# Four-layer image network: attention, frequency mixer, attention, group-normalised attention, with residuals

A Trainium2 kernel in raw Bass, and a series of changes to it. Each change is traced through the code, then its result is given.

The kernel runs 8 images through four layers as a software pipeline: `JOBS` lists one job per layer and image, with an empty entry before the last layer, and in each slot every engine works on jobs of different ages. PE does the matmuls and transposes, the scalar engine takes exponentials and copies PSUM to SBUF, the vector engine evacuates PSUM, computes statistics and adds residuals, and Pool scales probabilities and normalises. All PSUM is one tensor, `banks`, whose 8 banks serve several purposes in turn, and many SBUF buffers are doubled by `half(job)`. Counting semaphores order the engines, most waits naming the count that the needed job's producer or the buffer's last reader gives. After the slot loops, separate code finishes the last jobs of layer 3.

## The inputs

The reference program's inputs, by name, type and shape:

~~~text
x: float32 [8, 16, 16, 128]
L0_conv_Wq: float32 [128, 16]
L0_conv_bq: float32 [16]
L0_conv_Wk: float32 [128, 16]
L0_conv_bk: float32 [16]
L0_conv_Wv: float32 [128, 128]
L0_conv_bv: float32 [128]
L0_conv_gamma: float32 [1]
L1_conv_w1: float32 [2, 8, 16, 16]
L1_conv_b1: float32 [2, 8, 16]
L1_conv_w2: float32 [2, 8, 16, 16]
L1_conv_b2: float32 [2, 8, 16]
L2_conv_Wq: float32 [128, 16]
L2_conv_bq: float32 [16]
L2_conv_Wk: float32 [128, 16]
L2_conv_bk: float32 [16]
L2_conv_Wv: float32 [128, 128]
L2_conv_bv: float32 [128]
L2_conv_gamma: float32 [1]
L3_conv_gn_gamma: float32 [128]
L3_conv_gn_beta: float32 [128]
L3_conv_wq: float32 [128, 128]
L3_conv_bq: float32 [128]
L3_conv_wk: float32 [128, 128]
L3_conv_bk: float32 [128]
L3_conv_wv: float32 [128, 128]
L3_conv_bv: float32 [128]
L3_conv_wo: float32 [128, 128]
L3_conv_bo: float32 [128]
~~~

## The kernel

This version passes the check below. Parts that the changes do not touch are left out, as marked.

~~~python
from collections import namedtuple
from contextlib import ExitStack
import numpy as np
import concourse.bass as bass
from concourse import mybir
BATCH, HEIGHT, WIDTH, C = 8, 16, 16, 128
TOKENS = HEIGHT * WIDTH
TILE = 128
TILES = TOKENS // TILE
LAYERS = 4
MIXER, NORMED = 1, 3
CQ = C // 8
CV = C + 1
BLOCKS, BS = 8, 16
GROUPS = 32
SHRINK = 0.01
WARM_UP = 3
EPS = 1e-6
SCALE3 = 1.0 / float(np.sqrt(np.float32(C)))
FMAX = 3.0e38
ROWS = [[0, 8, 1, 2, 3, 13, 14, 15], [4, 5, 6, 7, 9, 10, 11, 12]]
XT_LOADS = [(0, 1), (1, 2), (2, 4), (4, BATCH)]
X_LOADS = [(0, 2), (2, BATCH)]
FIXED = 4
HALF = (TILE // 2 + FIXED // 2, TILE // 2)
SUMS = sum(HALF)
FREQ = 2 * SUMS
# ... lines 28 to 67 left out
CONSTANTS = ["cas", "forward", "backward", "mask", "half_average"]
CONSTANT_WIDTHS = [C, FREQ, TILES * TILE, C, C]
Job = namedtuple("Job", "layer image")
JOBS = [Job(layer, image) for layer in range(LAYERS) for image in range(BATCH)]
JOBS.insert(NORMED * BATCH, None)
SLOTS = len(JOBS) + 1
LAST = JOBS[-1]
def job_at(slot, back):
    return JOBS[slot - back] if 0 <= slot - back < len(JOBS) else None
def attends(job):
    return job is not None and job.layer != MIXER
def mixes(job):
    return job is not None and job.layer == MIXER
def scales(job):
    return attends(job) and job.layer > MIXER
def is_plain(job):
    return attends(job) and job.layer != NORMED
def by_age(now, plain, normed):
    if is_plain(job_at(now, plain)):
        return job_at(now, plain)
    last = job_at(now, normed)
    return last if last is not None and last.layer == NORMED else None
def plain_pair(job):
    return is_plain(job) and job.image % PAIR == 0
def nth(job):
    before = job.layer - (job.layer > MIXER)
    return (0 if mixes(job) else before * BATCH) + job.image + 1
PREPARED = {5: ["mixer0", "mixer1"], 7: ["mixer2", "mixer3"], 19: ["weights3", "values3"],
            21: ["bias3"]}
PAIR = 2
def completed_pair(job):
    if job is None or job.layer != NORMED - 1 or job.image % PAIR != PAIR - 1:
        return None
    return job.image // PAIR
HC = C // 2
HC = C // 2
GROUP = 32
GROUPED = C // GROUP
COLUMNS = ["b1k", "b1n", "b2k", "b2n", "gn_gamma", "gn_beta", "bq3", "bv3",
           "gamma0", "gamma2", "bq0", "bk0", "bq2", "bk2"]
def prepared_until(slot):
    return sum(len(names) for now, names in PREPARED.items() if now <= slot)
def build(nc, x_rows_d, x_t_d, ident_columns_d, constants_d, plain_d, values0_d, values_d,
          blocks_d, layer3_d, out):
    fp32 = mybir.dt.float32
    ALU = mybir.AluOpType
    ACT = mybir.ActivationFunctionType
    ctx = ExitStack()
    with ctx:
        def sb(name, shape):
            return ctx.enter_context(nc.sbuf_tensor(name, shape, fp32))
        def sem(name):
            return ctx.enter_context(nc.semaphore(name))
# ... lines 121 to 182 left out
        banks = ctx.enter_context(nc.psum_tensor("banks", [128, 8, 512], fp32))
        def half(job):
            return job.image % 2
        QUARTER_BANKS = [0, 1, 6, 7]
# ... lines 187 to 199 left out
        def prepared_strip(k):
            return banks[:, 2, k * TOKENS:k * TOKENS + C + 3]
        def mean_bank(pair):
            return banks[:, 3 if pair < 2 else 6, 0:PAIR]
        def variance_bank(pair):
            return banks[:, 2 if pair == 0 else 7, 0:PAIR]
        def g_bank(job):
            return banks[:, 7 if job.image == 0 else 4, 0:TOKENS]
        def y_bank(job):
            return banks[:, half(job), 0:TOKENS]
        def result_bank(job):
            return banks[:, 4 if job.image >= BATCH - PAIR else 6 + half(job), :]
        next_to_last_turned_bank, next_to_last_mixed_bank = banks[:, 6, :], banks[:, 3, 0:TOKENS]
        def last_turned_bank(tile):
            return banks[:, 5 if tile else 7, 0:TOKENS].rearrange("p (m t) -> p m t", m=TILES)
        def last_mixed_bank(tile):
            return banks[:, 0 if tile else 2, 0:TILE]
        ident_loaded = sem("ident_loaded")
        plain_loaded = sem("plain_loaded")
        values0_loaded = sem("values0_loaded")
        values_loaded = sem("values_loaded")
        blocks_loaded = sem("blocks_loaded")
        constants_loaded = sem("constants_loaded")
        layer3_loaded = sem("layer3_loaded")
        xt_loaded = [sem(f"xt_loaded{k}") for k in range(len(XT_LOADS))]
        x_loaded = [sem(f"x_loaded{k}") for k in range(len(X_LOADS))]
        stored = sem("stored")
        next_to_last_copied, next_to_last_mixed = sem("next_to_last_copied"), sem(
            "next_to_last_mixed")
        last_scaled, last_turned_psum = sem("last_scaled"), sem("last_turned_psum")
        last_turned_ready, last_mixed = sem("last_turned_ready"), sem("last_mixed")
        last_done = sem("last_done")
        warm_up_ready = sem("warm_up_ready")
        strip_psum, strip_taken = sem("strip_psum"), sem("strip_taken")
        weights_ready = {n: sem(f"weights_ready{n}") for n in (0, 2, 3)}
# ... lines 235 to 273 left out
        def strided(t, start, step, length):
            at = t[:, start:start + 1]
            return bass.AP(at.tensor, at.offset, [list(at.ap[0]), [step, 2], [1, length]])
        def flat(t):
            return t.rearrange("p t k -> p (t k)")
        def halves(columns):
            return columns.rearrange("p (a b) -> p a b", a=2)
# ... lines 281 to 285 left out
        def load_x(engine, k):
            begin, end = X_LOADS[k]
            at = TILES * C
            engine.dma_start(rows[:, begin:end].rearrange("p b t c -> p (b t c)"),
                             x_rows_d[:, begin * at:end * at]).then_inc(x_loaded[k], 16)
# ... lines 291 to 307 left out
        def _(pool):
# ... lines 309 to 379 left out
            def activate_other(job):
# ... lines 381 to 384 left out
                for side in range(2):
                    own = slice(side * HC, (side + 1) * HC)
                    pool.tensor_scalar(
                        halves(hidden[HC:C, half(job), side]),
                        strided(first[own, half(job)], SUMS, -SUMS, SUMS),
                        column["b1n"][own], 0.0, ALU.add, ALU.max).then_inc(other_act_ready, 1)
            def normalize(job):
                i = job.image
# ... lines 393 to 395 left out
                pool.tensor_scalar(normed[:, i % 4, :], stream[:, i, :], gn_scale[:, i:i + 1],
                                   gn_shift[:, i:i + 1], ALU.mult, ALU.add).then_inc(
                                       normed_ready, 1)
            def slot(now):
                this, ahead, weighed = job_at(now, 0), job_at(now, -1), by_age(now, 2, 1)
                scale_pair = completed_pair(job_at(now, 6))
                spread_pair = completed_pair(job_at(now, 5))
                if ahead is not None and ahead.layer == NORMED:
                    normalize(ahead)
                if spread_pair is not None:
                    channel_spreads(spread_pair)
                if scale_pair is not None:
                    norm_scales(scale_pair)
                if scales(weighed) and weighed != LAST:
                    scale_probs(weighed)
                if mixes(this):
                    activate_other(this)
            pool.memset(minus_half[:, :], -0.5).then_inc(pool_constants, 1)
            attention_rows()
            mixer_matrices()
            pool.wait_ge(pool_constants, 1)
            for now in range(SLOTS):
                slot(now)
        @block.tensor
        def _(pe):
            def small_products(b, wq_t, bk_wk_t, bq, bq_rows):
                bk, wk_t = bk_wk_t[:, 0:1], bk_wk_t[:, 1:C + 1]
                nc.tensor.matmul(b[:, 0:C + 1], wq_t, bk_wk_t, start=True, stop=True)
                nc.tensor.matmul(b[:, C + 1:C + 2], wk_t, bq, start=True, stop=True)
                return nc.tensor.matmul(b[:, C + 2:C + 3], bq_rows, bk, start=True, stop=True)
            def prepare(name, k):
                b = prepared_strip(k)
# ... lines 428 to 447 left out
                else:
                    nc.tensor.matmul(b[:, 0:C], b2_t, i_plus_b[:, :], start=True, stop=False)
                    nc.tensor.matmul(b[:, 0:C], ident, a2, start=False, stop=True)
                    mm = nc.tensor.matmul(b[:, C:C + 1], i_plus_b[:, :], column["b2k"],
                                          start=True, stop=True)
                mm.then_inc(strip_psum, 1)
            def project_u(job):
                wait_channels_first(pe, job)
                pe.wait_ge(u_ready, nth(job) - 1)
                if job.image == 0:
                    pe.wait_ge(group_var_ready, 1)
                    pe.wait_ge(weights_ready[NORMED], 1)
                nc.tensor.matmul(u_bank, uw[:, 0:C], channels_first(job), start=True,
# ... lines 461 to 506 left out
            def energies(job):
                pe.wait_ge(u_ready, nth(job))
                if job.image == 0:
                    pe.wait_ge(negated_ready, (nth(job) - 1) * TILES)
                for tile in range(TILES):
                    mm = nc.tensor.matmul(
                        energy_bank(job)[:, tile * TOKENS:(tile + 1) * TOKENS],
                        u[:, half(job), tile, :], channels_first(job), start=True, stop=True)
                mm.then_inc(energy_psum, 1)
# ... lines 516 to 530 left out
            def transpose_probs(job):
                if job == JOBS[0]:
                    pe.wait_ge(ident_loaded, 16)
                if nth(job) > 1:
                    pe.wait_ge(probs_t_ready, nth(job) - 1)
                ready = scaled_ready if scales(job) else probs_ready
                before = (nth(job) - 1 - (BATCH if scales(job) else 0)) * TILES
                for tile in range(TILES):
                    pe.wait_ge(ready, before + tile + 1)
                    for m in range(TILES):
                        at = m * TOKENS + tile * TILE
                        mm = nc.tensor.transpose(
                            probs_t_bank[:, at:at + TILE],
                            probs[:, half(job), tile, m * TILE:(m + 1) * TILE], ident)
                mm.then_inc(probs_t_psum, 1)
            def mix_values(job):
                pe.wait_ge(probs_t_ready, nth(job))
                pe.wait_ge(v_ready, nth(job))
                n, i = job
                if i > 0:
                    pe.wait_ge(layer_done[n], i)
                elif n == NORMED:
                    pe.wait_ge(layer_done[n - 1], BATCH)
                elif n == MIXER + 1:
                    pe.wait_ge(layer_done[MIXER], BATCH)
                values_of = v[:, i]
                if n == 0:
                    for tile in range(TILES):
                        for m in range(TILES):
                            mm = nc.tensor.matmul(
                                mixed_bank[:, tile * C:(tile + 1) * C],
                                probs_t[:, half(job), m, tile * TILE:(tile + 1) * TILE],
                                values_of[:, m, 0:C], start=(m == 0), stop=(m == TILES - 1))
                else:
                    for m in range(TILES):
                        mm = nc.tensor.matmul(mixed_bank, values_of[:, m, 0:C],
                                              probs_t[:, half(job), m, :],
                                              start=(m == 0), stop=(m == TILES - 1))
                mm.then_inc(mixed_psum, 1)
            def transpose_last(tile):
                if tile > 0:
                    pe.wait_ge(probs_t_ready, nth(LAST) - 2)
                pe.wait_ge(last_scaled, tile + 1)
                for m in range(TILES):
                    mm = nc.tensor.transpose(
                        last_turned_bank(tile)[:, m],
                        probs[:, half(LAST), tile, m * TILE:(m + 1) * TILE], ident)
                mm.then_inc(last_turned_psum, 1)
            def transpose_next_to_last():
                job = JOBS[-2]
                pe.wait_ge(turned_ready, BATCH)
                pe.wait_ge(group_var_ready, BATCH // PAIR)
                pe.wait_ge(scaled_ready, (nth(job) - BATCH) * TILES)
                for tile in range(TILES):
                    for m in range(TILES):
                        at = m * TOKENS + tile * TILE
                        mm = nc.tensor.transpose(
                            next_to_last_turned_bank[:, at:at + TILE],
                            probs[:, half(job), tile, m * TILE:(m + 1) * TILE], ident)
                mm.then_inc(probs_t_psum, 1)
            def mix_next_to_last():
                job = JOBS[-2]
                pe.wait_ge(next_to_last_copied, 1)
                pe.wait_ge(v_ready, nth(LAST))
                for m in range(TILES):
                    mm = nc.tensor.matmul(next_to_last_mixed_bank, v[:, job.image, m, 0:C],
                                          probs_t[:, half(job), m, :],
                                          start=(m == 0), stop=(m == TILES - 1))
                mm.then_inc(next_to_last_mixed, 1)
            def mix_last(tile):
                pe.wait_ge(last_turned_ready, tile + 1)
                pe.wait_ge(u_ready, nth(LAST))
                pe.wait_ge(v_ready, nth(LAST))
                for m in range(TILES):
                    mm = nc.tensor.matmul(
                        last_mixed_bank(tile), v[:, LAST.image, m, 0:C],
                        probs_t[:, half(LAST), m, tile * TILE:(tile + 1) * TILE],
                        start=(m == 0), stop=(m == TILES - 1))
                mm.then_inc(last_mixed, 1)
            def forward_tokens(job):
                i = job.image
                pe.wait_ge(layer_done[0], i + 1)
                if i == 0:
                    pe.wait_ge(constants_loaded, 16)
                    pe.wait_ge(u_ready, BATCH)
                    pe.wait_ge(strip_taken, prepared_until(BATCH))
                sums_and_differences = halves(z_bank)
                at = 0
                for tile in range(TILES):
                    pairs = HALF[tile]
                    mm = nc.tensor.matmul(sums_and_differences[:, :, at:at + pairs],
                                          rows[:, i, tile, :],
                                          halves(views["forward"][:, 2 * at:2 * (at + pairs)]),
                                          start=True, stop=True)
                    at += pairs
                mm.then_inc(z_psum, 1)
            def first_product(job):
                i = job.image
                pe.wait_ge(z_ready, i + 1)
                if i == 0:
                    pe.wait_ge(mixer_ready, 2)
                    pe.wait_ge(v_ready, BATCH)
                else:
                    pe.wait_ge(first_ready, i)
                b = w_bank
                nc.tensor.matmul(b[:, 0:SUMS], mixer[:, 0], z[:, half(job), 0:SUMS],
                                 start=True, stop=True)
                nc.tensor.matmul(b[:, SUMS:FREQ], mixer[:, 1], z[:, half(job), SUMS:FREQ],
                                 start=True, stop=True).then_inc(w_psum, 1)
            def second_product(job):
                i = job.image
                pe.wait_ge(act_ready, (i + 1) * 2)
                pe.wait_ge(other_act_ready, (i + 1) * 2)
                if i == 0:
                    pe.wait_ge(mixer_ready, 6)
                if i < 2:
                    pe.wait_ge(negated_ready, BATCH * TILES)
                else:
                    pe.wait_ge(y_ready, i - 1)
                skip = FIXED // 2
                for tile, (at, step) in enumerate(((0, SUMS + skip), (HALF[0], SUMS))):
                    for side in range(2):
                        o = y_bank(job)[side * HC:(side + 1) * HC, tile * TILE:(tile + 1) * TILE]
                        mm = nc.tensor.matmul(
                            halves(o), second[:, side],
                            strided(hidden[:, half(job), side], at, step, TILE // 2),
                            start=True, stop=True)
                mm.then_inc(y_psum, 1)
            def backward_channels(job):
                i = job.image
                pe.wait_ge(y_ready, i + 1)
                if i == 0:
                    pe.wait_ge(negated_ready, BATCH * TILES)
                elif i == 1:
                    pe.wait_ge(layer_done[0], BATCH)
                else:
                    pe.wait_ge(g_ready, i)
                if i == BATCH - 1:
                    pe.wait_ge(layer_done[MIXER], i)
                for tile in range(TILES):
                    mm = nc.tensor.matmul(g_bank(job)[:, tile * C:(tile + 1) * C],
                                          y[:, half(job), tile * TILE:(tile + 1) * TILE],
                                          views["cas"], start=True, stop=True)
                mm.then_inc(g_psum, 1)
            def turn(job):
                i = job.image
                if i >= BATCH - PAIR:
                    pe.wait_ge(g_ready, i + 1)
                if i < 2:
                    pe.wait_ge(negated_ready, BATCH * TILES)
                    pe.wait_ge(g_ready, 1)
                else:
                    pe.wait_ge(layer_done[MIXER], i - 1)
                for tile in range(TILES):
                    at = TOKENS + tile * TILE
                    nc.tensor.transpose(result_bank(job)[:, at:at + TILE], rows[:, i, tile, :],
                                        ident)
            def backward_tokens(job):
                i = job.image
                pe.wait_ge(g_ready, i + 1)
                for tile in range(TILES):
                    mm = nc.tensor.matmul(result_bank(job)[:, tile * TILE:(tile + 1) * TILE],
                                          g[:, half(job), tile, :],
                                          views["backward"][:, tile * TILE:(tile + 1) * TILE],
                                          start=True, stop=True)
                mm.then_inc(back_psum, 1)
            def group_means(pair):
                pe.wait_ge(mean_sum_ready, pair + 1)
                if pair < 2:
                    pe.wait_ge(v_ready, (BATCH + BATCH - PAIR) + pair * PAIR)
                elif pair > 2:
                    pe.wait_ge(group_mean_ready, pair)
                nc.tensor.matmul(mean_bank(pair), views["half_average"],
                                 mean_sum[:, pair * PAIR:(pair + 1) * PAIR],
                                 start=True, stop=True).then_inc(group_mean_psum, 1)
            def group_variances(pair):
                pe.wait_ge(spread_ready, pair + 1)
                if pair == 0:
                    pe.wait_ge(u_ready, 2 * BATCH)
                else:
                    pe.wait_ge(negated_ready, 2 * BATCH * TILES)
                    pe.wait_ge(group_var_ready, pair)
                nc.tensor.matmul(variance_bank(pair), views["half_average"],
                                 spread[:, pair * PAIR:(pair + 1) * PAIR],
                                 start=True, stop=True).then_inc(variance_psum, 1)
            def slot(now):
                this, back1, back2, back3 = (job_at(now, k) for k in range(4))
                mean_pair, variance_pair = (completed_pair(job_at(now, k)) for k in (5, 6))
                if plain_pair(back2):
                    energies_of_pair(back2)
                if mixes(this):
                    forward_tokens(this)
                if attends(back1) and not is_plain(back1) and back1 != LAST:
                    energies(back1)
                if plain_pair(this):
                    project_pair(this, now)
                if attends(this) and not is_plain(this):
                    project_u(this)
                if plain_pair(back1):
                    values_of_pair(back1)
                if mean_pair is not None:
                    group_means(mean_pair)
                if variance_pair is not None:
                    group_variances(variance_pair)
                if now in PREPARED:
                    pe.wait_ge(u_ready, nth(this))
                    for k, name in enumerate(PREPARED[now]):
                        prepare(name, k)
                if mixes(back2) and by_age(now, 4, 3):
                    second_product(back2)
                if by_age(now, 4, 3):
                    mix_values(by_age(now, 4, 3))
                if mixes(back3):
                    backward_channels(back3)
                if mixes(back2) and not by_age(now, 4, 3):
                    second_product(back2)
                if mixes(this):
                    first_product(this)
                if attends(this) and not is_plain(this):
                    project_v(this)
                if this == LAST:
                    energies(this)
                if mixes(back3):
                    turn(back3)
                    backward_tokens(back3)
                if by_age(now, 3, 2):
                    transpose_probs(by_age(now, 3, 2))
            pe.wait_ge(warm_up_ready, 1)
            for _ in range(WARM_UP):
                nc.tensor.matmul(banks[:, 0, 0:TOKENS], warm_up[:, 0:C], warm_up[:, :],
                                 start=True, stop=True)
            pe.wait_ge(plain_loaded, 16)
            for now in range(len(JOBS)):
                slot(now)
            transpose_next_to_last()
            mix_values(JOBS[-3])
            mix_next_to_last()
            for tile in range(TILES):
                transpose_last(tile)
            for tile in range(TILES):
                mix_last(tile)
        @block.scalar
        def _(act):
            def move_u(job):
                act.wait_ge(u_psum, nth(job))
                nc.scalar.activation(flat(u[:, half(job)]), u_bank, ACT.Identity,
# ... lines 777 to 784 left out
            def exponents(job):
                for tile in range(TILES):
# ... lines 787 to 789 left out
                    nc.scalar.activation(probs[:, half(job), tile, :], negated[:, half(job), tile, :],
                                         ACT.Exp, bias=lowest[:, half(job), tile:tile + 1],
                                         scale=-1.0,
                                         accum_out=total[:, half(job), tile:tile + 1]).then_inc(
                                             probs_ready, 1)
            def move_probs(job):
                act.wait_ge(probs_t_psum, nth(job))
                nc.scalar.activation(flat(probs_t[:, half(job)]), probs_t_bank,
                                     ACT.Copy).then_inc(probs_t_ready, 1)
            def move_z(job):
                act.wait_ge(z_psum, job.image + 1)
                nc.scalar.activation(z[:, half(job)], z_bank, ACT.Copy).then_inc(z_ready, 1)
            def move_of_sums(job):
                act.wait_ge(w_psum, job.image + 1)
                nc.scalar.activation(of_sums[:, half(job)], w_bank[:, 0:SUMS],
                                     ACT.Copy).then_inc(of_sums_ready, 1)
# ... lines 806 to 813 left out
            def move_turned(job):
                act.wait_ge(back_psum, job.image + 1)
                nc.scalar.activation(turned[:, half(job)], result_bank(job)[:, TOKENS:2 * TOKENS],
                                     ACT.Copy).then_inc(turned_ready, 1)
            def slot(now):
                this, back1, back2, back3 = (job_at(now, k) for k in range(4))
                if by_age(now, 4, 3):
                    move_probs(by_age(now, 4, 3))
                if mixes(this):
                    move_z(this)
                if mixes(back3):
                    move_g(back3)
                if attends(this) and not is_plain(this):
                    move_u(this)
                if by_age(now, 2, 1):
                    exponents(by_age(now, 2, 1))
                if plain_pair(this):
                    move_pair(this)
                if mixes(back2):
                    shrink_top(back2)
                if mixes(this):
                    move_of_sums(this)
                if mixes(back3):
                    move_turned(back3)
# ... lines 838 to 844 left out
                if now == 0:
                    load_x(act, 0)
                    act.dma_start(values[:, :], values_d).then_inc(values_loaded, 16)
                    load_x(act, 1)
                if now == 3:
                    act.dma_start(layer3[:, :], layer3_d).then_inc(layer3_loaded, 16)
            for tile in range(TILES):
                act.wait_ge(last_turned_psum, tile + 1)
                nc.scalar.activation(probs_t[:, half(LAST), :, tile * TILE:(tile + 1) * TILE],
                                     last_turned_bank(tile), ACT.Copy).then_inc(
                                         last_turned_ready, 1)
            act.wait_ge(last_done, 2)
            store(act, BATCH - 1, TILE, TILE)
        @block.vector
        def _(dve):
            def attention_weights(b):
                nc.vector.tensor_scalar(uw[:, :], b[:, 1:C + 2], -SCALE3, None,
                                        ALU.mult).then_inc(weights_ready[3], 1)
                nc.vector.tensor_scalar(vw[3][:, C:CV], b[:, 0:1], SCALE3, None,
                                        ALU.mult).then_inc(weights_ready[3], 1)
                nc.vector.tensor_scalar(vb[3][:, C:CV], b[:, C + 2:C + 3], SCALE3, None,
                                        ALU.mult).then_inc(weights_ready[3], 1)
            def gated_values(n):
                loaded = values0 if n == 0 else values
                gamma = column["gamma0" if n == 0 else "gamma2"]
                dve.wait_ge(values0_loaded if n == 0 else values_loaded, 16)
                nc.vector.tensor_scalar(vw[n][:, 0:C], loaded[:, 0:C], gamma, None,
                                        ALU.mult).then_inc(weights_ready[n], 1)
                nc.vector.tensor_scalar(vb[n][:, 0:C], loaded[:, C:2 * C], gamma,
                                        None, ALU.mult).then_inc(weights_ready[n], 1)
            def take_prepared(name, k, made):
                dve.wait_ge(strip_psum, made)
                b = prepared_strip(k)
                if name == "weights3":
                    attention_weights(b)
                elif name == "values3":
                    nc.vector.tensor_copy(vw[3][:, 0:C], b[:, 0:C]).then_inc(weights_ready[3], 1)
                elif name == "bias3":
                    dve.wait_ge(values_loaded, 16)
                    nc.vector.tensor_tensor(vb[3][:, 0:C], b[:, 0:C], values[:, 2 * C:3 * C],
                                            ALU.add).then_inc(weights_ready[3], 1)
                else:
                    k = int(name[-1])
                    if k < 2:
                        nc.vector.tensor_copy(mixer[:, k], b[:, 0:C]).then_inc(mixer_ready, 1)
                    else:
                        at = (k - 2) * HC
                        nc.vector.tensor_copy(second[at:at + HC, 0], b[0:HC, 0:HC])
                        nc.vector.tensor_copy(second[at:at + HC, 1], b[HC:C, HC:C]).then_inc(
                            mixer_ready, 1)
                if name == "mixer3":
                    for k, sign in ((0, -1.0), (1, 1.0)):
                        nc.vector.tensor_scalar(y_bias[:, k:k + 1], b[:, C:C + 1], column["b2n"],
                                                sign * SHRINK, ALU.add, ALU.add).then_inc(
                                                    mixer_ready, 1)
                made = {"weights3": (weights_ready[3], 3), "values3": (weights_ready[3], 4),
                        "bias3": (weights_ready[3], 5), "mixer3": (mixer_ready, 6)}
                ready, count = made.get(name, (mixer_ready, int(name[-1]) + 1))
                dve.wait_ge(ready, count)
                nc.vector.sem_inc(strip_taken, 1)
            def move_v(job):
                if job.image == 0:
                    dve.wait_ge(weights_ready[NORMED], 5)
                dve.wait_ge(v_psum, nth(job))
                nc.vector.tensor_tensor(
                    v[:, job.image], value_bank.rearrange("p (t k) -> p t k", t=TILES),
                    vb[NORMED][:, :].unsqueeze(1).to_broadcast([TILE, TILES, CV]),
                    ALU.add).then_inc(v_ready, 1)
            def move_pair_of_v(job):
                i = job.image
# ... lines 915 to 939 left out
            def invert_total(job, tile):
                dve.wait_ge(probs_ready, (nth(job) - 1) * TILES + tile + 1)
                nc.vector.reciprocal(inverse[:, job.image % 4, tile:tile + 1],
                                     total[:, half(job), tile:tile + 1]).then_inc(
                                         inverse_ready, 1)
            def add_residual(job):
                n, i = job
                dve.wait_ge(mixed_psum, nth(job))
                if n == 0:
                    if i in (X_LOADS[0][0], X_LOADS[1][0]):
                        dve.wait_ge(x_loaded[0 if i == 0 else 1], 16)
                    dve.wait_ge(inverse_ready, nth(job) * TILES)
                    for tile in range(TILES):
                        add = nc.vector.scalar_tensor_tensor(
                            rows[:, i, tile, :], mixed_bank[:, tile * C:(tile + 1) * C],
                            inverse[:, i % 4, tile:tile + 1], rows[:, i, tile, :], ALU.mult,
                            ALU.add)
                else:
                    if n == NORMED:
                        dve.wait_ge(normed_ready, i + 1)
                    add = nc.vector.tensor_tensor(stream[:, i, :], mixed_bank,
                                                  stream[:, i, :], ALU.add)
                add.then_inc(layer_done[n], 1)
            def copy_next_to_last():
                dve.wait_ge(probs_t_psum, nth(LAST) - 1)
                nc.vector.tensor_copy(flat(probs_t[:, half(JOBS[-2])]),
                                      next_to_last_turned_bank).then_inc(next_to_last_copied, 1)
            def add_next_to_last_residual():
                dve.wait_ge(next_to_last_mixed, 1)
                own = stream[:, JOBS[-2].image, :]
                nc.vector.tensor_tensor(own, next_to_last_mixed_bank, own, ALU.add).then_inc(
                    layer_done[NORMED], 1)
            def scale_last(tile):
                dve.wait_ge(inverse_ready, (nth(LAST) - 1) * TILES + tile + 1)
                nc.vector.tensor_scalar(
                    probs[:, half(LAST), tile, :], probs[:, half(LAST), tile, :],
                    inverse[:, LAST.image % 4, tile:tile + 1], None, ALU.mult).then_inc(
                        last_scaled, 1)
            def add_last_residual(tile):
                dve.wait_ge(last_mixed, tile + 1)
                own = stream[:, LAST.image, tile * TILE:(tile + 1) * TILE]
                nc.vector.tensor_tensor(own, last_mixed_bank(tile), own, ALU.add).then_inc(
                    last_done, 1)
            def channel_stats(job):
                i = job.image
                dve.wait_ge(layer_done[NORMED - 1], i + 1)
                nc.vector.bn_stats(stats[:, i].rearrange("p e s -> p (e s)"),
                                   stream[:, i, :]).then_inc(stats_ready, 1)
            def sum_means(pair):
                this = slice(pair * PAIR, (pair + 1) * PAIR)
                dve.wait_ge(stats_ready, (pair + 1) * PAIR)
                nc.vector.tensor_tensor(mean_sum[:, this], stats[:, this, 0, 1],
                                        stats[:, this, 1, 1], ALU.add).then_inc(mean_sum_ready, 1)
            def move_means(pair):
                dve.wait_ge(group_mean_psum, pair + 1)
                nc.vector.tensor_copy(group_mean[:, pair * PAIR:(pair + 1) * PAIR],
                                      mean_bank(pair)).then_inc(group_mean_ready, 1)
            def shifted_variance(pair):
                dve.wait_ge(variance_psum, pair + 1)
                nc.vector.tensor_scalar(group_var[:, pair * PAIR:(pair + 1) * PAIR],
                                        variance_bank(pair), EPS, None,
                                        ALU.add).then_inc(group_var_ready, 1)
            def shrink(job):
                i = job.image
# ... lines 1004 to 1019 left out
            def activate(job):
# ... lines 1021 to 1024 left out
                for side in range(2):
                    own = slice(side * HC, (side + 1) * HC)
                    nc.vector.tensor_scalar(hidden[0:HC, half(job), side], first[own, half(job)],
                                            column["b1k"][own], 0.0, ALU.add, ALU.max).then_inc(
                                                act_ready, 1)
            def add_turned(job):
                i = job.image
                dve.wait_ge(back_psum, i + 1)
                dve.wait_ge(turned_ready, i + 1)
                nc.vector.tensor_tensor(stream[:, i, :], result_bank(job)[:, 0:TOKENS],
                                        turned[:, half(job)],
                                        ALU.add).then_inc(layer_done[MIXER], 1)
            def slot(now):
                this, back1, back2, back3 = (job_at(now, k) for k in range(4))
                moved_pair, shifted_pair = (completed_pair(job_at(now, k)) for k in (5, 6))
                weighed, mixed = by_age(now, 2, 1), by_age(now, 4, 3)
                if plain_pair(back2) or scales(weighed) and not is_plain(weighed):
                    negate_energies(weighed)
                if plain_pair(back1):
                    move_pair_of_v(back1)
                if moved_pair is not None:
                    move_means(moved_pair)
                if shifted_pair is not None:
                    shifted_variance(shifted_pair)
                for k, name in enumerate(PREPARED.get(now, [])):
                    take_prepared(name, k, prepared_until(now))
                if weighed is not None:
                    invert_total(weighed, 0)
                if plain_pair(weighed):
                    invert_total(weighed, 1)
                if mixed is not None:
                    add_residual(mixed)
                if mixes(back2):
                    shrink(back2)
                if attends(this) and not is_plain(this):
                    move_v(this)
                if weighed is not None and not plain_pair(weighed):
                    invert_total(weighed, 1)
                if mixes(this):
                    partners_results(this)
                    activate(this)
                if mixed is not None and mixed.layer == NORMED - 1:
                    channel_stats(mixed)
                if completed_pair(mixed) is not None:
                    sum_means(completed_pair(mixed))
                if mixes(back3):
                    add_turned(back3)
                if plain_pair(back2):
                    negate_energies(back1)
                if this == LAST:
                    negate_energies(this)
                if now == 6:
                    gated_values(2)
            nc.vector.memset(warm_up[:, :], 0.0).then_inc(warm_up_ready, 1)
            dve.wait_ge(ident_loaded, 16)
            gated_values(0)
            for now in range(len(JOBS)):
                slot(now)
            copy_next_to_last()
            for tile in range(TILES):
                invert_total(LAST, tile)
                scale_last(tile)
            add_residual(JOBS[-3])
            add_next_to_last_residual()
            for tile in range(TILES):
                add_last_residual(tile)
def kernel(**inputs):
    import concourse.bacc as bacc
    from concourse.bass_utils import run_bass_kernel_spmd
    a = {k: np.asarray(t) for k, t in inputs.items()}
    tables = {k: t.astype(np.float32) for k, t in shape_constants().items()}
    def side_by_side(parts):
        return np.ascontiguousarray(np.concatenate(parts, axis=1))
    def grouped(bias):
        return np.tile(np.pad(bias, (0, GROUP - CQ)), GROUPED)
    def rows(bias):
        return np.broadcast_to(bias[None, :], (C, C))
    def stacked(w):
        return w.transpose(1, 2, 0, 3).reshape(C, 2, BS)
    w1, w2 = a["L1_conv_w1"], a["L1_conv_w2"]
    b1, b2 = a["L1_conv_b1"].reshape(2, C), a["L1_conv_b2"].reshape(2, C)
    cols = [b1[0], b1[1], b2[0], b2[1], a["L3_conv_gn_gamma"], a["L3_conv_gn_beta"],
            a["L3_conv_bq"], a["L3_conv_bv"],
            np.broadcast_to(a["L0_conv_gamma"], (C,)), np.broadcast_to(a["L2_conv_gamma"], (C,)),
            grouped(a["L0_conv_bq"]), grouped(a["L0_conv_bk"]), grouped(a["L2_conv_bq"]),
            grouped(a["L2_conv_bk"])]
    plain = np.stack([np.stack([a[f"L{n}_conv_{w}"] for w in ("Wq", "Wk")], axis=1)
                      for n in (0, 2)], axis=1)
    x = a["x"][:, np.array(ROWS)].reshape(BATCH, TILES, TILE, C)
    arrays = {
        "x_rows": np.ascontiguousarray(x.transpose(2, 0, 1, 3)).reshape(TILE, -1),
        "x_t": np.ascontiguousarray(x.transpose(3, 0, 1, 2)).reshape(C, -1),
        "ident_columns": side_by_side([tables["ident"], np.stack(cols, axis=1)]),
        "constants": side_by_side([tables[n] for n in CONSTANTS]),
        "plain": np.ascontiguousarray(np.pad(plain, ((0, 0), (0, 0), (0, 0), (0, GROUP - CQ)))),
        "values0": side_by_side([a["L0_conv_Wv"], rows(a["L0_conv_bv"])]),
        "values": side_by_side([a["L2_conv_Wv"], rows(a["L2_conv_bv"]),
                                rows(a["L3_conv_bo"])]),
        "blocks": np.ascontiguousarray(np.stack(
            [stacked(w1), stacked(w2), stacked(w2.transpose(0, 1, 3, 2))], axis=2)),
        "layer3": side_by_side([a["L3_conv_wq"].T, a["L3_conv_bk"][:, None], a["L3_conv_wk"].T,
                                a["L3_conv_wv"].T, a["L3_conv_wo"]]),
    }
    nc = bacc.Bacc("TRN2", target_bir_lowering=False, num_devices=1)
    args = [nc.dram_tensor(f"in_{n}", t.shape, mybir.dt.float32, kind="ExternalInput").ap()
            for n, t in arrays.items()]
    out = nc.dram_tensor("out", (C, BATCH, TOKENS), mybir.dt.float32,
                         kind="ExternalOutput").ap()
    build(nc, *args, out)
    r = run_bass_kernel_spmd(nc, [{f"in_{n}": t for n, t in arrays.items()}], core_ids=[0])
    tokens = r.results[0]["out"].transpose(1, 2, 0).reshape(BATCH, HEIGHT, WIDTH, C)
    return np.ascontiguousarray(tokens[:, np.argsort(np.ravel(ROWS))])
~~~

## The check

Each version is built for the chip and then run in the instruction-level simulator with its race detector on. The run must end, and the outputs must be finite and agree with the reference within bounds. A version can fail by a data race (a PSUM bank conflict among them), a semaphore race, a deadlock, NaN or inf, wrong values, a read of memory that it has not written, or a refusal by the build. The simulator fills memory that was never written with NaN and refuses most reads of bytes that still belong to an earlier tile.

## Change 1, to the kernel above

~~~diff
--- before.py
+++ after.py
@@ -209,11 +209,10 @@
             return banks[:, half(job), 0:TOKENS]
         def result_bank(job):
             return banks[:, 4 if job.image >= BATCH - PAIR else 6 + half(job), :]
-        next_to_last_turned_bank, next_to_last_mixed_bank = banks[:, 6, :], banks[:, 3, 0:TOKENS]
         def last_turned_bank(tile):
-            return banks[:, 5 if tile else 7, 0:TOKENS].rearrange("p (m t) -> p m t", m=TILES)
+            return banks[:, 6 + tile, 0:TOKENS].rearrange("p (m t) -> p m t", m=TILES)
         def last_mixed_bank(tile):
-            return banks[:, 0 if tile else 2, 0:TILE]
+            return banks[:, 2 + tile, 0:TILE]
         ident_loaded = sem("ident_loaded")
         plain_loaded = sem("plain_loaded")
         values0_loaded = sem("values0_loaded")
@@ -224,8 +223,6 @@
         xt_loaded = [sem(f"xt_loaded{k}") for k in range(len(XT_LOADS))]
         x_loaded = [sem(f"x_loaded{k}") for k in range(len(X_LOADS))]
         stored = sem("stored")
-        next_to_last_copied, next_to_last_mixed = sem("next_to_last_copied"), sem(
-            "next_to_last_mixed")
         last_scaled, last_turned_psum = sem("last_scaled"), sem("last_turned_psum")
         last_turned_ready, last_mixed = sem("last_turned_ready"), sem("last_mixed")
         last_done = sem("last_done")
@@ -568,35 +565,15 @@
                                               start=(m == 0), stop=(m == TILES - 1))
                 mm.then_inc(mixed_psum, 1)
             def transpose_last(tile):
-                if tile > 0:
-                    pe.wait_ge(probs_t_ready, nth(LAST) - 2)
+                if tile == 0:
+                    pe.wait_ge(turned_ready, BATCH)
+                    pe.wait_ge(group_var_ready, BATCH // PAIR)
                 pe.wait_ge(last_scaled, tile + 1)
                 for m in range(TILES):
                     mm = nc.tensor.transpose(
                         last_turned_bank(tile)[:, m],
                         probs[:, half(LAST), tile, m * TILE:(m + 1) * TILE], ident)
                 mm.then_inc(last_turned_psum, 1)
-            def transpose_next_to_last():
-                job = JOBS[-2]
-                pe.wait_ge(turned_ready, BATCH)
-                pe.wait_ge(group_var_ready, BATCH // PAIR)
-                pe.wait_ge(scaled_ready, (nth(job) - BATCH) * TILES)
-                for tile in range(TILES):
-                    for m in range(TILES):
-                        at = m * TOKENS + tile * TILE
-                        mm = nc.tensor.transpose(
-                            next_to_last_turned_bank[:, at:at + TILE],
-                            probs[:, half(job), tile, m * TILE:(m + 1) * TILE], ident)
-                mm.then_inc(probs_t_psum, 1)
-            def mix_next_to_last():
-                job = JOBS[-2]
-                pe.wait_ge(next_to_last_copied, 1)
-                pe.wait_ge(v_ready, nth(LAST))
-                for m in range(TILES):
-                    mm = nc.tensor.matmul(next_to_last_mixed_bank, v[:, job.image, m, 0:C],
-                                          probs_t[:, half(job), m, :],
-                                          start=(m == 0), stop=(m == TILES - 1))
-                mm.then_inc(next_to_last_mixed, 1)
             def mix_last(tile):
                 pe.wait_ge(last_turned_ready, tile + 1)
                 pe.wait_ge(u_ready, nth(LAST))
@@ -760,13 +737,11 @@
                 nc.tensor.matmul(banks[:, 0, 0:TOKENS], warm_up[:, 0:C], warm_up[:, :],
                                  start=True, stop=True)
             pe.wait_ge(plain_loaded, 16)
-            for now in range(len(JOBS)):
+            for now in range(SLOTS):
                 slot(now)
-            transpose_next_to_last()
-            mix_values(JOBS[-3])
-            mix_next_to_last()
             for tile in range(TILES):
                 transpose_last(tile)
+            mix_values(JOBS[-2])
             for tile in range(TILES):
                 mix_last(tile)
         @block.scalar
@@ -848,6 +823,7 @@
                     load_x(act, 1)
                 if now == 3:
                     act.dma_start(layer3[:, :], layer3_d).then_inc(layer3_loaded, 16)
+            move_probs(JOBS[-2])
             for tile in range(TILES):
                 act.wait_ge(last_turned_psum, tile + 1)
                 nc.scalar.activation(probs_t[:, half(LAST), :, tile * TILE:(tile + 1) * TILE],
@@ -872,8 +848,8 @@
                                         ALU.mult).then_inc(weights_ready[n], 1)
                 nc.vector.tensor_scalar(vb[n][:, 0:C], loaded[:, C:2 * C], gamma,
                                         None, ALU.mult).then_inc(weights_ready[n], 1)
-            def take_prepared(name, k, made):
-                dve.wait_ge(strip_psum, made)
+            def take_prepared(name, k, made_before):
+                dve.wait_ge(strip_psum, made_before + k + 1)
                 b = prepared_strip(k)
                 if name == "weights3":
                     attention_weights(b)
@@ -960,15 +936,6 @@
                     add = nc.vector.tensor_tensor(stream[:, i, :], mixed_bank,
                                                   stream[:, i, :], ALU.add)
                 add.then_inc(layer_done[n], 1)
-            def copy_next_to_last():
-                dve.wait_ge(probs_t_psum, nth(LAST) - 1)
-                nc.vector.tensor_copy(flat(probs_t[:, half(JOBS[-2])]),
-                                      next_to_last_turned_bank).then_inc(next_to_last_copied, 1)
-            def add_next_to_last_residual():
-                dve.wait_ge(next_to_last_mixed, 1)
-                own = stream[:, JOBS[-2].image, :]
-                nc.vector.tensor_tensor(own, next_to_last_mixed_bank, own, ALU.add).then_inc(
-                    layer_done[NORMED], 1)
             def scale_last(tile):
                 dve.wait_ge(inverse_ready, (nth(LAST) - 1) * TILES + tile + 1)
                 nc.vector.tensor_scalar(
@@ -1047,7 +1014,7 @@
                 if shifted_pair is not None:
                     shifted_variance(shifted_pair)
                 for k, name in enumerate(PREPARED.get(now, [])):
-                    take_prepared(name, k, prepared_until(now))
+                    take_prepared(name, k, prepared_until(now - 1))
                 if weighed is not None:
                     invert_total(weighed, 0)
                 if plain_pair(weighed):
@@ -1080,12 +1047,12 @@
             gated_values(0)
             for now in range(len(JOBS)):
                 slot(now)
-            copy_next_to_last()
             for tile in range(TILES):
                 invert_total(LAST, tile)
                 scale_last(tile)
-            add_residual(JOBS[-3])
-            add_next_to_last_residual()
+                if tile == 0:
+                    add_residual(JOBS[-3])
+            add_residual(JOBS[-2])
             for tile in range(TILES):
                 add_last_residual(tile)
 def kernel(**inputs):
~~~

The change sends `JOBS[-2]` through the regular path, moves `last_turned_bank` and `last_mixed_bank`, and has `take_prepared` wait for its own strip. Two things are to be checked: whether PE's write of a later `prepared_strip` is kept apart from the vector engine's read of an earlier one in bank 2, and whether every reader of banks 6 and 7 has finished before `transpose_last` writes them.

`PREPARED[5]` holds `mixer0` and `mixer1`, so in slot 5 PE calls `prepare` twice. `prepared_strip(0)` starts at column 0 of bank 2, `prepared_strip(1)` at column 256 of the same bank, and each call ends with `mm.then_inc(strip_psum, 1)`. The vector engine now receives `prepared_until(4)`, which is 0, so its copy for `mixer0` waits only for count 1. PE goes on to `mixer1`. No wait for that copy can stand before it: in the kernel above the same copy needs count 2, and such a wait would hang.

So the vector engine can read `b[:, 0:C]` while PE writes columns from 256 on, both over 128 partitions. Disjoint columns do not help: the Trainium skill's PSUM page makes two engines in one bank and quadrant a collision.

For banks 6 and 7, `transpose_last(0)` waits for `turned_ready` 8 and `group_var_ready` 4, and `last_scaled` follows `add_turned` and `move_means` on the vector engine. The data race is in bank 2, slots earlier.

Verdict: it fails with a data race.

Result: the version failed with a data race.

~~~text
PsumBankConflict: PSUM bank conflict (core 0): DVE READ(banks) and the earlier PE WRITE(banks) both use PSUM bank 2, partitions 0-31, and nothing orders them: the earlier instruction is PE instruction #93 and engine DVE is only synchronized with PE instructions through #92. Two engines may not access one 2048-byte PSUM bank within the same 32-partition quadrant at the same time, reads included and whether or not their bytes overlap (here partitions 0-127 on PE and 0-127 on DVE): the bank is one single-ported RAM per partition and the hardware does not arbitrate. On trn2 the NEFF runs to completion and NRT reports TRAINIUM_NC_ERROR_TYPE_PSUM_COLLISION (NRT_EXEC_COMPLETED_WITH_ERR, code 1004), a colliding read can return corrupted data and a colliding Activation or DVE write is mostly dropped; measured for every pairing of a PE write, an Activation read or write and a DVE read or write in one block, clean across quadrants and across banks. Order the two with a semaphore wait, or put them on different banks. (neuron-cc's scheduler fences such pairs, in a pass concourse does not run; Tile serializes the accesses to each PSUM bank.)
[cut]
~~~

## Change 2, to the kernel above

~~~diff
--- before.py
+++ after.py
@@ -87,6 +87,14 @@
         return job_at(now, plain)
     last = job_at(now, normed)
     return last if last is not None and last.layer == NORMED else None
+WHOLE, BY_HALVES = (slice(0, C),), (slice(0, C // 2), slice(C // 2, C))
+def array_columns(slot):
+    between = mixes(job_at(slot, 0)) and by_age(slot, 4, 3) is None
+    return BY_HALVES if between else WHOLE
+def turned_at(job):
+    if 0 < job.image < BATCH // 2 + 1:
+        return (job.image, job.image + 1) if job.image % 2 else ()
+    return (job.image,)
 def plain_pair(job):
     return is_plain(job) and job.image % PAIR == 0
 def nth(job):
@@ -418,6 +426,11 @@
                 slot(now)
         @block.tensor
         def _(pe):
+            def product(parts, out_rows, weights, moving):
+                for own in parts:
+                    mm = nc.tensor.matmul(out_rows[own], weights[:, own], moving, start=True,
+                                          stop=True)
+                return mm
             def small_products(b, wq_t, bk_wk_t, bq, bq_rows):
                 bk, wk_t = bk_wk_t[:, 0:1], bk_wk_t[:, 1:C + 1]
                 nc.tensor.matmul(b[:, 0:C + 1], wq_t, bk_wk_t, start=True, stop=True)
@@ -607,7 +620,7 @@
                         probs_t[:, half(LAST), m, tile * TILE:(tile + 1) * TILE],
                         start=(m == 0), stop=(m == TILES - 1))
                 mm.then_inc(last_mixed, 1)
-            def forward_tokens(job):
+            def forward_tokens(job, parts):
                 i = job.image
                 pe.wait_ge(layer_done[0], i + 1)
                 if i == 0:
@@ -618,13 +631,12 @@
                 at = 0
                 for tile in range(TILES):
                     pairs = HALF[tile]
-                    mm = nc.tensor.matmul(sums_and_differences[:, :, at:at + pairs],
-                                          rows[:, i, tile, :],
-                                          halves(views["forward"][:, 2 * at:2 * (at + pairs)]),
-                                          start=True, stop=True)
+                    mm = product(parts, sums_and_differences[:, :, at:at + pairs],
+                                 rows[:, i, tile, :],
+                                 halves(views["forward"][:, 2 * at:2 * (at + pairs)]))
                     at += pairs
                 mm.then_inc(z_psum, 1)
-            def first_product(job):
+            def first_product(job, parts):
                 i = job.image
                 pe.wait_ge(z_ready, i + 1)
                 if i == 0:
@@ -633,10 +645,9 @@
                 else:
                     pe.wait_ge(first_ready, i)
                 b = w_bank
-                nc.tensor.matmul(b[:, 0:SUMS], mixer[:, 0], z[:, half(job), 0:SUMS],
-                                 start=True, stop=True)
-                nc.tensor.matmul(b[:, SUMS:FREQ], mixer[:, 1], z[:, half(job), SUMS:FREQ],
-                                 start=True, stop=True).then_inc(w_psum, 1)
+                product(parts, b[:, 0:SUMS], mixer[:, 0], z[:, half(job), 0:SUMS])
+                product(parts, b[:, SUMS:FREQ], mixer[:, 1],
+                        z[:, half(job), SUMS:FREQ]).then_inc(w_psum, 1)
             def second_product(job):
                 i = job.image
                 pe.wait_ge(act_ready, (i + 1) * 2)
@@ -656,7 +667,7 @@
                             strided(hidden[:, half(job), side], at, step, TILE // 2),
                             start=True, stop=True)
                 mm.then_inc(y_psum, 1)
-            def backward_channels(job):
+            def backward_channels(job, parts):
                 i = job.image
                 pe.wait_ge(y_ready, i + 1)
                 if i == 0:
@@ -685,14 +696,13 @@
                     at = TOKENS + tile * TILE
                     nc.tensor.transpose(result_bank(job)[:, at:at + TILE], rows[:, i, tile, :],
                                         ident)
-            def backward_tokens(job):
+            def backward_tokens(job, parts):
                 i = job.image
                 pe.wait_ge(g_ready, i + 1)
                 for tile in range(TILES):
-                    mm = nc.tensor.matmul(result_bank(job)[:, tile * TILE:(tile + 1) * TILE],
-                                          g[:, half(job), tile, :],
-                                          views["backward"][:, tile * TILE:(tile + 1) * TILE],
-                                          start=True, stop=True)
+                    mm = product(parts, result_bank(job)[:, tile * TILE:(tile + 1) * TILE],
+                                 g[:, half(job), tile, :],
+                                 views["backward"][:, tile * TILE:(tile + 1) * TILE])
                 mm.then_inc(back_psum, 1)
             def group_means(pair):
                 pe.wait_ge(mean_sum_ready, pair + 1)
@@ -715,11 +725,12 @@
                                  start=True, stop=True).then_inc(variance_psum, 1)
             def slot(now):
                 this, back1, back2, back3 = (job_at(now, k) for k in range(4))
+                parts = array_columns(now)
                 mean_pair, variance_pair = (completed_pair(job_at(now, k)) for k in (5, 6))
                 if plain_pair(back2):
                     energies_of_pair(back2)
                 if mixes(this):
-                    forward_tokens(this)
+                    forward_tokens(this, parts)
                 if attends(back1) and not is_plain(back1) and back1 != LAST:
                     energies(back1)
                 if plain_pair(this):
@@ -741,18 +752,19 @@
                 if by_age(now, 4, 3):
                     mix_values(by_age(now, 4, 3))
                 if mixes(back3):
-                    backward_channels(back3)
+                    backward_channels(back3, parts)
                 if mixes(back2) and not by_age(now, 4, 3):
                     second_product(back2)
                 if mixes(this):
-                    first_product(this)
+                    first_product(this, parts)
                 if attends(this) and not is_plain(this):
                     project_v(this)
                 if this == LAST:
                     energies(this)
                 if mixes(back3):
-                    turn(back3)
-                    backward_tokens(back3)
+                    for i in turned_at(back3):
+                        turn(Job(MIXER, i))
+                    backward_tokens(back3, parts)
                 if by_age(now, 3, 2):
                     transpose_probs(by_age(now, 3, 2))
             pe.wait_ge(warm_up_ready, 1)
~~~

The change adds `product`, which splits some matmuls into two column halves in slots chosen by `array_columns`, and uses `turned_at` to regroup the `turn` calls. Two things are to be checked: whether the pieces written to `out_rows[own]` together equal the whole product, and whether `result_bank` is free of its earlier image when `turn` runs ahead for images 2 and 4.

`product` writes `out_rows[own]` from `weights[:, own]` and the whole `moving`. Output partition p of a matmul uses only weight column p, and `BY_HALVES` names columns 0 to 63 and 64 to 127, each once. Every piece sums its full contraction with `start=True` and `stop=True`, and the halves lie in different quadrants, so no piece disturbs another. `array_columns` gives halves in slots 12 to 15. The increment sits on the last piece, and matmuls complete in program order, so the pieces equal the whole product.

`turned_at` yields 0, then 1 and 2, then 3 and 4, then 5, 6, 7: each image once. Image 2 is turned in slot 12 and image 4 in slot 14, both into bank 6. `turn` waits for `layer_done[MIXER]` at `i - 1`, so 1 and 3, which `add_turned` gives for images 0 and 2, the bank's previous users. `add_turned` itself waits for `turned_ready`, so `move_turned` has read too. Their `backward_tokens` were issued in slots 11 and 13, so both waits end.

Verdict: it passes the check.

Result: the version passed the check.

## Change 3, on top of change 2

~~~diff
--- before.py
+++ after.py
@@ -679,9 +679,8 @@
                 if i == BATCH - 1:
                     pe.wait_ge(layer_done[MIXER], i)
                 for tile in range(TILES):
-                    mm = nc.tensor.matmul(g_bank(job)[:, tile * C:(tile + 1) * C],
-                                          y[:, half(job), tile * TILE:(tile + 1) * TILE],
-                                          views["cas"], start=True, stop=True)
+                    mm = product(parts, g_bank(job)[:, tile * C:(tile + 1) * C],
+                                 y[:, half(job), tile * TILE:(tile + 1) * TILE], views["cas"])
                 mm.then_inc(g_psum, 1)
             def turn(job):
                 i = job.image
~~~

The change makes `backward_channels` issue its matmuls through `product`, with the `parts` it already receives. Two things are to be checked: whether each column half of `y` yields the matching partition half of `g_bank(job)`, and whether the one `g_psum` increment on the last matmul covers every piece that `move_g` reads.

The stationary operand is `y[:, half(job), tile * TILE:(tile + 1) * TILE]`, 128 columns wide, and `views["cas"]` moves. Output partition t is column t of that operand against `cas`. `product` pairs columns 0 to 63 with partitions 0 to 63 of `g_bank(job)`, and 64 to 127 with 64 to 127. Halves apply in slots 12 to 15, where `back3` is images 1 to 4, all in bank 4; other images get one slice of 128. Each piece contracts all channels with `start=True, stop=True`. That flag clears written bits, not data, so columns 0 to 127 of tile 0 survive tile 1, and the halves match.

With halves there are four matmuls per image. `mm` ends as tile 1's second half, and `mm.then_inc(g_psum, 1)` still fires once per image. The Trainium skill's TensorE page states that MATMULs start and complete in program order, so that increment follows the other three pieces. The waits on `y_ready` and on the bank's previous reader (`layer_done[0]` 8 for image 1, then `g_ready`) stand before the loop and hold all four.

Verdict: it passes the check.

Result: the version passed the check.

## Change 4, to the kernel above

~~~diff
--- before.py
+++ after.py
@@ -209,11 +209,10 @@
             return banks[:, half(job), 0:TOKENS]
         def result_bank(job):
             return banks[:, 4 if job.image >= BATCH - PAIR else 6 + half(job), :]
-        next_to_last_turned_bank, next_to_last_mixed_bank = banks[:, 6, :], banks[:, 3, 0:TOKENS]
         def last_turned_bank(tile):
-            return banks[:, 5 if tile else 7, 0:TOKENS].rearrange("p (m t) -> p m t", m=TILES)
+            return banks[:, 6 + tile, 0:TOKENS].rearrange("p (m t) -> p m t", m=TILES)
         def last_mixed_bank(tile):
-            return banks[:, 0 if tile else 2, 0:TILE]
+            return banks[:, 2 + tile, 0:TILE]
         ident_loaded = sem("ident_loaded")
         plain_loaded = sem("plain_loaded")
         values0_loaded = sem("values0_loaded")
@@ -224,8 +223,6 @@
         xt_loaded = [sem(f"xt_loaded{k}") for k in range(len(XT_LOADS))]
         x_loaded = [sem(f"x_loaded{k}") for k in range(len(X_LOADS))]
         stored = sem("stored")
-        next_to_last_copied, next_to_last_mixed = sem("next_to_last_copied"), sem(
-            "next_to_last_mixed")
         last_scaled, last_turned_psum = sem("last_scaled"), sem("last_turned_psum")
         last_turned_ready, last_mixed = sem("last_turned_ready"), sem("last_mixed")
         last_done = sem("last_done")
@@ -576,27 +573,6 @@
                         last_turned_bank(tile)[:, m],
                         probs[:, half(LAST), tile, m * TILE:(m + 1) * TILE], ident)
                 mm.then_inc(last_turned_psum, 1)
-            def transpose_next_to_last():
-                job = JOBS[-2]
-                pe.wait_ge(turned_ready, BATCH)
-                pe.wait_ge(group_var_ready, BATCH // PAIR)
-                pe.wait_ge(scaled_ready, (nth(job) - BATCH) * TILES)
-                for tile in range(TILES):
-                    for m in range(TILES):
-                        at = m * TOKENS + tile * TILE
-                        mm = nc.tensor.transpose(
-                            next_to_last_turned_bank[:, at:at + TILE],
-                            probs[:, half(job), tile, m * TILE:(m + 1) * TILE], ident)
-                mm.then_inc(probs_t_psum, 1)
-            def mix_next_to_last():
-                job = JOBS[-2]
-                pe.wait_ge(next_to_last_copied, 1)
-                pe.wait_ge(v_ready, nth(LAST))
-                for m in range(TILES):
-                    mm = nc.tensor.matmul(next_to_last_mixed_bank, v[:, job.image, m, 0:C],
-                                          probs_t[:, half(job), m, :],
-                                          start=(m == 0), stop=(m == TILES - 1))
-                mm.then_inc(next_to_last_mixed, 1)
             def mix_last(tile):
                 pe.wait_ge(last_turned_ready, tile + 1)
                 pe.wait_ge(u_ready, nth(LAST))
@@ -760,13 +736,11 @@
                 nc.tensor.matmul(banks[:, 0, 0:TOKENS], warm_up[:, 0:C], warm_up[:, :],
                                  start=True, stop=True)
             pe.wait_ge(plain_loaded, 16)
-            for now in range(len(JOBS)):
+            for now in range(SLOTS):
                 slot(now)
-            transpose_next_to_last()
-            mix_values(JOBS[-3])
-            mix_next_to_last()
             for tile in range(TILES):
                 transpose_last(tile)
+            mix_values(JOBS[-2])
             for tile in range(TILES):
                 mix_last(tile)
         @block.scalar
@@ -848,6 +822,7 @@
                     load_x(act, 1)
                 if now == 3:
                     act.dma_start(layer3[:, :], layer3_d).then_inc(layer3_loaded, 16)
+            move_probs(JOBS[-2])
             for tile in range(TILES):
                 act.wait_ge(last_turned_psum, tile + 1)
                 nc.scalar.activation(probs_t[:, half(LAST), :, tile * TILE:(tile + 1) * TILE],
@@ -960,15 +935,6 @@
                     add = nc.vector.tensor_tensor(stream[:, i, :], mixed_bank,
                                                   stream[:, i, :], ALU.add)
                 add.then_inc(layer_done[n], 1)
-            def copy_next_to_last():
-                dve.wait_ge(probs_t_psum, nth(LAST) - 1)
-                nc.vector.tensor_copy(flat(probs_t[:, half(JOBS[-2])]),
-                                      next_to_last_turned_bank).then_inc(next_to_last_copied, 1)
-            def add_next_to_last_residual():
-                dve.wait_ge(next_to_last_mixed, 1)
-                own = stream[:, JOBS[-2].image, :]
-                nc.vector.tensor_tensor(own, next_to_last_mixed_bank, own, ALU.add).then_inc(
-                    layer_done[NORMED], 1)
             def scale_last(tile):
                 dve.wait_ge(inverse_ready, (nth(LAST) - 1) * TILES + tile + 1)
                 nc.vector.tensor_scalar(
@@ -1080,12 +1046,12 @@
             gated_values(0)
             for now in range(len(JOBS)):
                 slot(now)
-            copy_next_to_last()
             for tile in range(TILES):
                 invert_total(LAST, tile)
                 scale_last(tile)
-            add_residual(JOBS[-3])
-            add_next_to_last_residual()
+                if tile == 0:
+                    add_residual(JOBS[-3])
+            add_residual(JOBS[-2])
             for tile in range(TILES):
                 add_last_residual(tile)
 def kernel(**inputs):
~~~

The change drops the special next-to-last functions, runs `JOBS[-2]` through the regular path, and moves `last_turned_bank` and `last_mixed_bank`. Two things are to be checked: whether the earlier readers of banks 6 and 7 are ordered before `transpose_last` without the deleted `turned_ready` and `group_var_ready` waits, and whether `mix_values(JOBS[-2])` and `add_residual` meet matching counts of `mixed_psum` and `layer_done[NORMED]`.

`transpose_last` writes bank 6 after `last_scaled` 1 and bank 7 after 2. `scale_last` gives those counts behind the vector engine's whole slot loop, and the Trainium skill's PSUM page calls that queue strict FIFO. In the loop, `add_turned` for image 7 waits for `turned_ready` 8 in slot 18, `move_means(3)` runs in slot 28, and `shifted_variance(3)` makes `group_var_ready` 4 in slot 29. So `last_scaled` implies both deleted waits. `move_probs(JOBS[-2])` reads `probs_t_bank`, bank 5: the kernel above guards its write to bank 5 with `probs_t_ready`.

PE's new slot 33 runs `mix_values(JOBS[-3])`, making `mixed_psum` 22, and `transpose_probs(JOBS[-2])`, making `probs_t_psum` 23. The added `move_probs` makes `probs_t_ready` 23. After `scale_last(0)`, `add_residual(JOBS[-3])` consumes 22 and makes `layer_done[NORMED]` 6. `mix_values(JOBS[-2])` waits for exactly 23 and 6, then makes `mixed_psum` 23 for `add_residual(JOBS[-2])`. `scale_last(1)` stands behind `add_residual(JOBS[-3])`, so in this tail it needs `mixed_psum` 22 from PE, already issued, and no circle forms. `mix_last`, now in banks 2 and 3, still waits for `u_ready` 24 and `v_ready` 24; the kernel above writes bank 2 behind both and bank 3 behind `v_ready` 24.

Verdict: it passes the check.

Result: the version passed the check.

## Change 5, on top of change 4

~~~diff
--- before.py
+++ after.py
@@ -223,6 +223,8 @@
         xt_loaded = [sem(f"xt_loaded{k}") for k in range(len(XT_LOADS))]
         x_loaded = [sem(f"x_loaded{k}") for k in range(len(X_LOADS))]
         stored = sem("stored")
+        next_to_last_copied, next_to_last_mixed = sem("next_to_last_copied"), sem(
+            "next_to_last_mixed")
         last_scaled, last_turned_psum = sem("last_scaled"), sem("last_turned_psum")
         last_turned_ready, last_mixed = sem("last_turned_ready"), sem("last_mixed")
         last_done = sem("last_done")
@@ -565,8 +567,9 @@
                                               start=(m == 0), stop=(m == TILES - 1))
                 mm.then_inc(mixed_psum, 1)
             def transpose_last(tile):
-                if tile > 0:
-                    pe.wait_ge(probs_t_ready, nth(LAST) - 2)
+                if tile == 0:
+                    pe.wait_ge(turned_ready, BATCH)
+                    pe.wait_ge(group_var_ready, BATCH // PAIR)
                 pe.wait_ge(last_scaled, tile + 1)
                 for m in range(TILES):
                     mm = nc.tensor.transpose(
~~~

The change declares two semaphores and, in `transpose_last`, replaces the `probs_t_ready` wait for the second tile with `turned_ready` and `group_var_ready` waits for the first. Two things are to be checked: whether `turned_ready` and `group_var_ready` reach `BATCH` and `BATCH // PAIR` without depending on this PE work, and whether the second tile's write to bank 7 is ordered after that bank's readers without `probs_t_ready`.

`move_turned` increments `turned_ready` once per mixer image, in slots 11 to 18: 8 increments against a wait for `BATCH`, 8. It needs `back_psum`, which `backward_tokens` gives in those same slots. `shifted_variance` increments `group_var_ready` for pairs 0 to 3 in slots 23, 25, 27 and 29: 4 against `BATCH // PAIR`, 4. It needs `variance_psum` from `group_variances` in those slots. All this PE work precedes `transpose_last`, which follows slot 33, so both waits end.

The second tile writes bank 7. Its printed users are `result_bank` for images 1, 3 and 5, `variance_bank` for pairs 1 to 3, and `g_bank` for image 0. `QUARTER_BANKS` also names it, but `group_variances` already writes it after `negated_ready` 32, the last of layer 2's energies. `turned_ready` 8 covers the scalar reads of turned rows, and `group_var_ready` 4 covers the variance reads and, on the vector engine's FIFO queue, `add_turned` before them. `backward_tokens` waited for `g_ready` 1. These PE waits stand before tile 0, so they hold tile 1 as well. The dropped `probs_t_ready` count, `nth(LAST) - 2`, is 22, and `mix_values(JOBS[-3])` already waited for 22 in slot 33.

Verdict: it passes the check.

Result: the version passed the check.
